# A change to a kernel

A Trainium2 kernel in raw Bass. Each change is traced through the code before it is run; then its result is given, and at the end why.

## The inputs

The reference program's inputs, by name, type and shape:

~~~text
x: float32 [4, 512, 128]
ctx_1024: float32 [4, 154, 128]
mask_Bx1xSxS2_ik1: int32 [4, 1, 512, 154]
L0_attn_Wk: float32 [128, 128]
L0_attn_Wq: float32 [128, 128]
L0_attn_Wv: float32 [128, 128]
L0_xattn_wq: float32 [128, 128]
L0_xattn_bq: float32 [128]
L0_xattn_wk: float32 [128, 128]
L0_xattn_bk: float32 [128]
L0_xattn_wv: float32 [128, 128]
L0_xattn_bv: float32 [128]
L0_xattn_wo: float32 [128, 128]
L0_xattn_bo: float32 [128]
L0_ffn_Wq: float32 [128, 128]
L0_ffn_bq: float32 [128]
L0_ffn_Wk: float32 [128, 128]
L0_ffn_bk: float32 [128]
L0_ffn_Wv: float32 [128, 128]
L0_ffn_bv: float32 [128]
L0_ffn_Wo: float32 [128, 128]
L0_ffn_bo: float32 [128]
L0_ffn_Wg: float32 [128, 8]
L0_ffn_bg: float32 [8]
L0_ffn_W1: float32 [8, 128, 512]
L0_ffn_b1: float32 [8, 512]
L0_ffn_W2: float32 [8, 512, 128]
L0_ffn_b2: float32 [8, 128]
L0_ffn_g1: float32 [128]
L0_ffn_be1: float32 [128]
L0_ffn_g2: float32 [128]
L0_ffn_be2: float32 [128]
~~~

## The kernel

This version passes the check below. Parts that the changes do not touch are left out, as marked.

~~~python
from contextlib import ExitStack
import numpy as np
import concourse.bass as bass
from concourse import mybir
F32 = mybir.dt.float32
F32R = mybir.dt.float32r
BF16 = mybir.dt.bfloat16
I32 = mybir.dt.int32
ALU = mybir.AluOpType
ACT = mybir.ActivationFunctionType
AX = mybir.AxisListType
P = 128
B = 4
S = 512
T = S // P
D = 128
H = 16
DH = D // H
HG = 4
G = H // HG
BLK = P // HG
KC = 154
KT0 = KC - P
NE = 8
FF = 512
FC = FF // P
NJ = NE * FC
EPS = 1e-5
NEG = -1e30
SCALE_A = float(1.0 / np.sqrt(np.float32(D)))
SCALE_H = float(1.0 / np.sqrt(np.float32(DH)))
ROW_B1 = 0
ROW_XBQ, ROW_XBK, ROW_FBQ, ROW_FBK, ROW_G1, ROW_BE1 = range(NJ, NJ + 6)
NROWS = NJ + 6
COL_FBQR, COL_FBKR = NROWS, NROWS + 1
VEC_XBV, VEC_XBO, VEC_FBV, VEC_FBO, VEC_G2, VEC_BE2 = range(6)
def shape_constants():
    eye = np.eye(P, dtype=np.float32)
    tri = np.where(np.arange(P)[None, :] > np.arange(P)[:, None], np.float32(NEG), np.float32(0))
    sel = np.zeros((4, P, G, P), np.float32)
    for which, slots in enumerate(((1, 2), (3,), (1, 3), (2,))):
        for g in range(G):
            for hh in range(HG):
                for j in slots:
                    for d in range(DH):
                        sel[which, (HG * g + hh) * DH + d, g, BLK * hh + DH * j + d] = 1
    rep = np.zeros((P, P), np.float32)
    for hh in range(HG):
        for k in range(KT0):
            rep[k, BLK * hh + k] = 1
    rot = np.zeros((P, P), np.float32)
    half = DH // 2
    for h in range(H):
        for d in range(half):
            rot[h * DH + half + d, h * DH + d] = -1
            rot[h * DH + d, h * DH + half + d] = 1
    inv = (1.0 / np.power(np.float32(10000.0), np.arange(0, DH, 2, dtype=np.float32) / np.float32(DH))).astype(np.float32)
    freqs = np.arange(S, dtype=np.float32)[:, None] * inv[None, :]
    emb = np.concatenate([freqs, freqs], axis=-1).astype(np.float32)
    cos = np.tile(np.cos(emb).T, (H, 1)).astype(np.float32)
    sin = np.tile(np.sin(emb).T, (H, 1)).astype(np.float32)
    misc = np.zeros((P, 64), np.float32)
    misc[:, 0:T] = -0.5
    misc[::BLK, 4] = 1.0
    misc[:, 8:8 + T * NE] = np.tile(NE - np.arange(NE), T)[None, :]
    return dict(eye=eye, tri=tri, sel=sel, rep=rep, rot=rot, cos=cos, sin=sin, misc=misc)
class Own:
    def __init__(self, eng, sem):
        self.eng, self.sem, self.n = eng, sem, 0
    def inc(self, ins):
        self.n += 1
        return ins.then_inc(self.sem, 1)
    def wait(self):
        if self.n:
            self.eng.wait_ge(self.sem, self.n)
H_BANKS, Y_BANK = (6, 5), 7
NEXP = 2 * G * T
PAIRS = ((0, 1), (4, 5), (2, 3))
UNITS = [(t, g) for t in range(T) for g in range(G)]
RING = 3
RING_ORDER = [(0, t, hh) for t in range(T) for hh in range(HG)]
for _g in range(G):
    _next = [(_g + 1, t, hh) for t in range(T) for hh in range(HG) if _g + 1 < G]
    RING_ORDER += _next[:2] + [(_g,)] + _next[2:]
ST_BANKS = (3, 4, 5, 3, 4, 5, 6, 7)
N_FRONT_LOADS = 6
N_LOADS = 16 + 6 + 7
MOE_GAPS = (("w0", 2), ("w1", 2), ("w2", 2), ("w3", 3), ("w4", 2), ("w5a", 2), ("w5b", 2), ("w6", 1), ("w7", 0),
            ("o0", 1), ("o1", 1), ("o2", 1), ("o3", 1),
            ("ta", 1), ("tb", 2), ("tc", 2), ("td", 2), ("te", 1), ("tf", 0),
            ("x0", 1), ("x1", 1), ("x2", 1), ("x3", 1), ("xq", 0))
MOE_FLUSH = ("w7", "o3", "xq")
X_GAPS = ("x0", "x1", "x2", "x3", "xq")
X_GAP_AT = {3: "x0", 7: "x1", 11: "x2", 15: "x3"}
ONE_H_BANK = ("o0", "o1", "o2", "o3", "x0", "x1", "x2", "x3")
def gap_chunks(label):
    n = 0
    for name, count in MOE_GAPS:
        if name == label:
            return range(n, n + count)
        n += count
    assert label == "all" and n == NJ, (label, n)
    return range(NJ)
def gap_downs(label):
    if label == "all":
        return range(NJ)
    done = 0
    for name, count in MOE_GAPS:
        n = gap_chunks(name).stop
        upto = n if name in MOE_FLUSH else max(n - 1, done)
        if name == label:
            return range(done, upto)
        done = upto
def gap_experts(label):
    return [j // FC for j in gap_downs(label) if j % FC == FC - 1]
def h_bank(j):
    for label in ONE_H_BANK:
        if j in gap_chunks(label):
            return H_BANKS[0]
    return H_BANKS[j % 2]
def h_free(j):
    return max([i + 1 for i in range(j) if h_bank(i) == h_bank(j)], default=0)
EXPERTS_BEFORE_F = gap_chunks("o3").stop // FC
assert EXPERTS_BEFORE_F * FC == gap_chunks("o3").stop
def s1_bank(g, t, hh):
    return RING_ORDER.index((g, t, hh)) % RING
def q2_bank(g):
    return RING_ORDER.index((g,)) % RING
def build(nc, x, ctx_in, mask, w, consts, comb_dram, out):
    stack = ExitStack()
    with stack:
        def sb(name, shape, dt=F32):
            return stack.enter_context(nc.sbuf_tensor(name, shape, dt))
        def sem(name):
            return stack.enter_context(nc.semaphore(name))
        eye = sb("eye", [P, P])
        eye_r = sb("eye_r", [P, P], F32R)
        eye_b = sb("eye_b", [P, P], BF16)
        tri_b = sb("tri_b", [P, P], BF16)
        sel_r = sb("sel_r", [P, 4, G, P], F32R)
        rep_b = sb("rep_b", [P, P], BF16)
        cos = sb("cos", [P, S])
        sin = sb("sin", [P, S])
        misc = sb("misc", [P, 64])
        exponent = misc[:, 0:T]
        ones_row = misc[:, 4:5]
        rank = misc[:, 8:8 + T * NE].rearrange("p (t e) -> p t e", t=T)
        euler = sb("euler", [P, T])
        wa = sb("wa", [P, 3, D])
        wx = sb("wx", [P, 4, D])
        wf = sb("wf", [P, 4, D])
        wfr = sb("wfr", [P, 2, D])
        wg = sb("wg", [P, NE])
        w1 = sb("w1", [P, NE, FF])
        w2 = sb("w2", [P, NJ, D])
        b2 = sb("b2", [NE, D])
        cols = sb("cols", [P, NROWS + 2])
        vecs = sb("vecs", [P, 6, D])
        bg = sb("bg", [P, NE])
        xin = sb("xin", [P, T, D])
        ctx = sb("ctx", [P, 2, D])
        msk = sb("msk", [P, T, KC], I32)
        stats = sb("stats", [P, 5, T, 6])
        lnw = sb("lnw", [P, 5, 5, T])
        mean = sb("mean", [P, 5, T])
        ve = sb("ve", [P, 5, T])
        rstd = sb("rstd", [P, 5, T])
        hat1 = sb("hat1", [P, T, D])
        hat3 = sb("hat3", [P, T, D])
        hatT = sb("hatT", [P, S])
        hatT0 = sb("hatT0", [P, S])
        kTa = sb("kTa", [P, S])
        qTa = sb("qTa", [P, S])
        va = sb("va", [P, T, D])
        nma = sb("nma", [P, T])
        nmas = sb("nmas", [P, T])
        rsa = sb("rsa", [P, T])
        ria = sb("ria", [P, T])
        xa = sb("xa", [P, T, D])
        xab = sb("xab", [P, T, D])
        ctxT = sb("ctxT", [P, KC])
        mb = sb("mb", [P, T, KC], BF16)
        mT = sb("mT", [P, S], BF16)
        mTt = sb("mTt", [BLK, S], BF16)
        kbd = sb("kbd", [P, G, HG, KC], F32R)
        ktail = sb("ktail", [P, G, P], F32R)
        vx = sb("vx", [P, H, BLK])
        vxt = sb("vxt", [P, G, P])
        pxt = sb("pxt", [P, 2, S])
        khi = sb("khi", [P, S], F32R)
        klo = sb("klo", [P, S], F32R)
        qhi = sb("qhi", [P, S], F32R)
        qlo = sb("qlo", [P, S], F32R)
        kst = sb("kst", [P, G, S], F32R)
        qst = sb("qst", [P, G, S], F32R)
        q2st = sb("q2st", [P, G, S], F32R)
        nm = sb("nm", [P, T, G, P], F32R)
        px = sb("px", [P, 2, HG, S])
        pa, pTa = px[:, 0], px[:, 1]
        rope_t, rope_f = px[:, 0], px[:, 1, 0:2]
        rep, rot = px[:, 1, 0, 0:P], px[:, 1, 0, P:2 * P]
        tri, rows = px[:, 1, 1, 0:P], px[0:NROWS, 1, 1, P:2 * P]
        ot = sb("ot", [P, G, S])
        sel = ot[:].rearrange("p w (g q) -> p w g q", g=G)
        rs = sb("rs", [P, T, H])
        on = sb("on", [P, T, D])
        onT = sb("onT", [P, S])
        x2 = sb("x2", [P, T, D])
        x2b = sb("x2b", [P, 2, T, D])
        vf = sb("vf", [P, T, H, BLK])
        x1T = sb("x1T", [P, 2, S])
        gt = sb("gt", [P, 10, T, NE])
        gs = sb("gs", [P, 9, T])
        comb = sb("comb", [P, T, NE])
        combT = sb("combT", [NE, S])
        combB = sb("combB", [P, S])
        hT = sb("hT", [P, 2, S])
        ys = sb("ys", [P, S])
        rT = sb("rT", [P, S])
        outb = sb("outb", [P, T, D])
        banks = stack.enter_context(nc.psum_tensor("banks", [P, 8, 512], F32))
        bank = [banks[:, i, :] for i in range(8)]
        k = {name: sem(name) for name in (
            "front_loaded", "loaded", "casts", "zeroed", "rows_turned", "bias_cols", "rot_cols", "setup_done",
            "x_loaded", "ctx_loaded", "mask_loaded", "experts_loaded",
            "ln_var0", "ln_var1", "ln_var2", "ln_var3", "ln_var4",
            "ln_rstd0", "ln_rstd1", "ln_rstd2", "ln_rstd3", "ln_rstd4",
            "ln_hat0", "ln_hat1", "ln_hat2", "ln_hat3",
            "ln_turned0", "ln_turned1", "ln_turned2", "ln_turned3", "ln_T0", "ln_T1", "ln_T2", "ln_T3",
            "a_kq", "a_vp", "a_k", "a_q", "a_v", "a_scores", "a_max", "a_probs", "a_turned", "a_probsT", "a_out",
            "a_done", "xab_ready",
            "c_turned", "ctxT_ready", "mb_ready", "m_turned", "mT_ready", "x_kv", "x_khi", "x_klo", "x_v",
            "x_kst_mm", "x_ktail", "x_kbd_act", "x_kbd_dve", "x_qproj", "x_qhi", "x_qlo", "x_qst_mm", "x_qst",
            "x_s1", "x_max", "x_q2_mm", "x_q2_act", "x_q2_dve", "x_s2", "x_exp", "x_st", "x_expt", "x_av", "x_ot",
            "o_turned", "on_ready", "on_turned", "onT_ready", "o_proj", "x2b_ready", "hat3b_ready",
            "f_proj", "f_vp", "f_rope", "f_full", "f_hi", "f_lo", "f_v", "f_st_mm", "f_qst0", "f_st", "f_s1", "f_max",
            "f_q2_mm", "f_q2", "f_s2", "f_exp", "f_av", "f_ot", "f_ot3",
            "g_logits", "g_biased", "g_shift", "g_exp", "g_comb", "g_turned", "combT_ready", "comb_stored", "comb_loaded",
            "h_ready", "h_act", "y_part", "y_scaled", "rT_added", "r_turned", "end_hat", "end_scaled",
            "out_ready", "out_stored", "dve_own",
        )}
        block = stack.enter_context(nc.Block())
        def bc(v):
            return vecs[:, v, :].unsqueeze(1).to_broadcast([P, T, D])
        def blk(hh):
            return slice(BLK * hh, BLK * (hh + 1))
        A_BANKS = (1, 1, 2, 0)
        XQ_BANKS = (1, 2, 4, 5)
        XQ2_BANKS = (4, 5, 2, 3)
        X_SUM_BANKS = (3, 3, 3, 0)
        X_HEAD_BANKS = (4, 1, 2, 3)
        def a_scores(t):
            first = P if t == 1 else 0
            return bank[A_BANKS[t]][:, first:first + (t + 1) * P]
        def diagonal(hh):
            return kbd[blk(hh), :, hh, :].rearrange("p (b g) k -> p b g k", b=2)
        def key_stacks(hh):
            return banks[blk(hh), 1:3, 0:2 * KC].rearrange("p b (g k) -> p b g k", g=2)
        @block.sync
        def _(sp):
            front_loads = [
                (eye[:], consts["eye"]), (tri, consts["tri"]), (misc[:], consts["misc"]),
                (wa[:, 0, :], w["L0_attn_Wk"]), (wa[:, 1, :], w["L0_attn_Wq"]), (wa[:, 2, :], w["L0_attn_Wv"]),
            ]
            loads = [
                (sel, consts["sel"].rearrange("w p g q -> p w g q")),
                (rep, consts["rep"]), (rot, consts["rot"]),
                (cos[:], consts["cos"]), (sin[:], consts["sin"]),
                (wx[:, 0, :], w["L0_xattn_wq"]), (wx[:, 1, :], w["L0_xattn_wk"]),
                (wx[:, 2, :], w["L0_xattn_wv"]), (wx[:, 3, :], w["L0_xattn_wo"]),
                (wf[:, 0, :], w["L0_ffn_Wq"]), (wf[:, 1, :], w["L0_ffn_Wk"]),
                (wf[:, 2, :], w["L0_ffn_Wv"]), (wf[:, 3, :], w["L0_ffn_Wo"]),
                (wg[:], w["L0_ffn_Wg"]), (b2[:], w["L0_ffn_b2"]),
                (rows[ROW_B1:NJ, :], w["L0_ffn_b1"].rearrange("e (c p) -> (e c) p", p=P)),
            ]
            for r, n in ((ROW_XBQ, "L0_xattn_bq"), (ROW_XBK, "L0_xattn_bk"), (ROW_FBQ, "L0_ffn_bq"),
                         (ROW_FBK, "L0_ffn_bk"), (ROW_G1, "L0_ffn_g1"), (ROW_BE1, "L0_ffn_be1")):
                loads.append((rows[r:r + 1, :], w[n].rearrange("(a d) -> a d", a=1)))
            for v, n in ((VEC_XBV, "L0_xattn_bv"), (VEC_XBO, "L0_xattn_bo"), (VEC_FBV, "L0_ffn_bv"),
                         (VEC_FBO, "L0_ffn_bo"), (VEC_G2, "L0_ffn_g2"), (VEC_BE2, "L0_ffn_be2")):
                loads.append((vecs[:, v, :], w[n].partition_broadcast(P)))
            loads.append((bg[:], w["L0_ffn_bg"].partition_broadcast(P)))
            expert_loads = [
                (w1[:], w["L0_ffn_W1"].rearrange("e d f -> d e f")),
                (w2[:], w["L0_ffn_W2"].rearrange("e (c p) d -> p (e c) d", p=P)),
            ]
            assert len(loads) == N_LOADS
            def load_x(b):
                sp.dma_start(xin[:], x[b].rearrange("(t p) d -> p t d", p=P)).then_inc(k["x_loaded"], 16)
            def load_ctx(b):
                sp.dma_start(ctx[:, 0, :], ctx_in[b, 0:P, :]).then_inc(k["ctx_loaded"], 16)
                sp.dma_start(ctx[0:KT0, 1, :], ctx_in[b, P:KC, :]).then_inc(k["ctx_loaded"], 16)
            def load_mask(b):
                sp.dma_start(msk[:], mask[b, 0].rearrange("(t p) k -> p t k", p=P)).then_inc(k["mask_loaded"], 16)
            def load_batch(b):
                if b < B:
                    sp.wait_ge(k["a_done"], b)
                    load_x(b)
                    sp.wait_ge(k["c_turned"], b)
                    load_ctx(b)
                    sp.wait_ge(k["mb_ready"], b)
                    load_mask(b)
            def load_comb(p, e):
                if NE * p + e:
                    sp.wait_ge(k["y_scaled"], NE * p + e)
                sp.dma_start(combB[:], comb_dram[p, e].partition_broadcast(P)).then_inc(k["comb_loaded"], 16)
# ... lines 307 to 329 left out
        def _(pool):
# ... lines 331 to 340 left out
            def rstd_of(n, b):
                pool.wait_ge(k[f"ln_var{n}"], b + 1)
                pool.tensor_tensor(rstd[:, n, :], ve[:, n, :], exponent, ALU.pow).then_inc(k[f"ln_rstd{n}"], 1)
# ... lines 344 to 357 left out
            def tail(p):
                n = p + 1
                add_experts(p - 1, "ta")
                if n < B:
                    rstd_of(1, n)
                    pool.tensor_tensor(xab[:], xa[:], bc(VEC_XBO), ALU.add).then_inc(k["xab_ready"], 1)
                add_experts(p - 1, "tb")
                add_experts(p - 1, "tc")
                if p >= 0:
                    rstd_of(3, p)
                add_experts(p - 1, "td")
                add_experts(p - 1, "te")
                add_experts(p - 1, "tf")
            def gate_exp(p):
                pool.wait_ge(k["g_shift"], p + 1)
                pool.tensor_tensor(gs[:, 6, :], euler[:], gs[:, 5, :], ALU.pow).then_inc(k["g_exp"], 1)
            def end(p):
                pool.wait_ge(k["end_hat"], T * (p + 1))
                pool.tensor_tensor(outb[:], outb[:], bc(VEC_G2), ALU.mult).then_inc(k["end_scaled"], 1)
                pool.wait_ge(k["end_scaled"], p + 1)
                pool.tensor_tensor(outb[:], outb[:], x2b[:, p % 2], ALU.add).then_inc(k["out_ready"], 1)
            def finish(p):
                rstd_of(4, p)
                end(p)
            def cross(n):
# ... lines 383 to 397 left out
                pool.tensor_tensor(hat3[:], hat3[:], bc(VEC_FBO), ALU.add).then_inc(k["hat3b_ready"], 1)
                for label in ("w4", "w5a", "w5b", "w6", "w7", "o0", "o1", "o2", "o3"):
                    add_experts(p, label)
            rstd_of(0, 0)
# ... lines 402 to 413 left out
        def _(act):
            def gelus(p, label):
                if p < 0:
                    return
                for j in gap_chunks(label):
                    act.wait_ge(k["h_ready"], NJ * p + j + 1)
                    if j >= 2:
                        act.wait_ge(k["y_part"], NJ * p + j - 1)
                    elif p:
                        act.wait_ge(k["y_part"], NJ * p)
                    act.activation(hT[:, j % 2, :], bank[h_bank(j)], ACT.Gelu,
                                   bias=cols[:, ROW_B1 + j:ROW_B1 + j + 1]).then_inc(k["h_act"], 1)
            def a_exps(n):
                if n:
                    act.wait_ge(k["f_av"], T * G * n - 1)
                for t in range(T):
                    act.wait_ge(k["a_max"], T * n + max(t, 1) + 1)
                    width = (t + 1) * P
                    act.activation(pa[:, t, 0:width], a_scores(t), ACT.Exp, bias=nmas[:, t:t + 1],
                                   scale=SCALE_A, accum_out=rsa[:, t:t + 1]).then_inc(k["a_probs"], 1)
            def a_probs_turned(n):
                if n:
                    act.wait_ge(k["f_av"], T * G * n)
                for t in range(T):
                    act.wait_ge(k["a_turned"], T * n + max(t, 1) + 1)
                    act.activation(pTa[:, t, 0:(t + 1) * P], a_scores(t), ACT.Copy).then_inc(k["a_probsT"], 1)
            def tail(p):
                n = p + 1
                after, ahead = p >= 0, n < B
                if ahead:
                    a_exps(n)
                    a_probs_turned(n)
                gelus(p - 1, "ta")
                gelus(p - 1, "tb")
                if after:
                    act.wait_ge(k["on_turned"], 2 * p + 2)
# ... lines 450 to 457 left out
                if ahead:
                    act.wait_ge(k["x_kv"], n + 1)
                    act.activation(khi[:, 0:KC], bank[0][:, 0:KC], ACT.Identity,
                                   bias=cols[:, ROW_XBK:ROW_XBK + 1]).then_inc(k["x_khi"], 1)
                gelus(p - 1, "td")
                if ahead:
                    act.wait_ge(k["x_kst_mm"], n + 1)
# ... lines 465 to 468 left out
                    act.activation(hatT[:], bank[4], ACT.Copy).then_inc(k["ln_T1"], 1)
                gelus(p - 1, "te")
                if ahead:
                    act.wait_ge(k["x_qproj"], n + 1)
                    act.activation(qhi[:], bank[0], ACT.Identity, bias=cols[:, ROW_XBQ:ROW_XBQ + 1]).then_inc(k["x_qhi"], 1)
                if after:
                    act.wait_ge(k["ln_turned3"], p + 1)
                    act.activation(x1T[:, p % 2, :], bank[3], ACT.Identity, bias=cols[:, ROW_BE1:ROW_BE1 + 1],
                                   scale=cols[:, ROW_G1:ROW_G1 + 1]).then_inc(k["ln_T3"], 1)
                gelus(p - 1, "tf")
                if ahead:
                    for g in (0, 2):
                        act.wait_ge(k["x_qst_mm"], G * n + g + 1)
                        act.activation(qst[:, g, :], bank[XQ_BANKS[g]], ACT.Copy).then_inc(k["x_qst"], 1)
            def comb_turned(p):
                act.wait_ge(k["g_turned"], p + 1)
                if p:
                    act.wait_ge(k["comb_stored"], 16 * p)
                act.activation(combT[:], bank[H_BANKS[0]][0:NE, :], ACT.Copy).then_inc(k["combT_ready"], 1)
            def cross(n):
                p = n - 1
# ... lines 490 to 523 left out
            def self_attention(b):
                def copy_stacks(g):
                    act.wait_ge(k["f_st_mm"], 2 * (G * b + g) + 1)
                    act.activation(qst[:, g, :], bank[ST_BANKS[2 * g]], ACT.Copy).then_inc(k["f_st"], 1)
                    act.wait_ge(k["f_st_mm"], 2 * (G * b + g) + 2)
                    act.activation(kst[:, g, :], bank[ST_BANKS[2 * g + 1]], ACT.Identity, bias=ones_row).then_inc(k["f_st"], 1)
                def copy_q2(g):
                    act.wait_ge(k["f_q2_mm"], G * b + g + 1)
                    act.activation(q2st[:, g, :], bank[q2_bank(g)], ACT.Copy).then_inc(k["f_q2"], 1)
                gelus(b - 1, "o0")
                gelus(b - 1, "o1")
                copy_stacks(1)
                copy_stacks(2)
                gelus(b - 1, "o2")
                gelus(b - 1, "o3")
                copy_q2(0)
                copy_stacks(3)
# ... lines 541 to 563 left out
        def _(dve):
# ... lines 565 to 568 left out
            def ln_stats(n, src):
                for t in range(T):
                    own.inc(dve.bn_stats(stats[:, n, t, :], src[:, t, :]))
            def ln_moments(n):
                own.wait()
                own.inc(dve.tensor_tensor(lnw[:, n, 0, :], stats[:, n, :, 1], stats[:, n, :, 4], ALU.add))
                own.inc(dve.tensor_tensor(lnw[:, n, 1, :], stats[:, n, :, 1], stats[:, n, :, 4], ALU.subtract))
                own.inc(dve.tensor_tensor(lnw[:, n, 2, :], stats[:, n, :, 2], stats[:, n, :, 5], ALU.add))
                own.wait()
                own.inc(dve.tensor_tensor(lnw[:, n, 3, :], lnw[:, n, 1, :], lnw[:, n, 1, :], ALU.mult))
                own.inc(dve.tensor_scalar(lnw[:, n, 4, :], lnw[:, n, 2, :], 1.0 / D, EPS, ALU.mult, ALU.add))
                own.inc(dve.tensor_scalar(mean[:, n, :], lnw[:, n, 0, :], 0.5, None, ALU.mult))
                own.wait()
                dve.scalar_tensor_tensor(ve[:, n, :], lnw[:, n, 3, :], 0.25, lnw[:, n, 4, :], ALU.mult,
                                         ALU.add).then_inc(k[f"ln_var{n}"], 1)
            def ln_rows(n, b, src, dst, ready):
                dve.wait_ge(k[f"ln_rstd{n}"], b + 1)
                for t in range(T):
                    dve.tensor_scalar(dst[:, t, :], src[:, t, :], mean[:, n, t:t + 1], rstd[:, n, t:t + 1],
                                      ALU.subtract, ALU.mult).then_inc(ready, 1)
            def scale_experts(p, label):
                if p < 0:
                    return
                for e in gap_experts(label):
                    dve.wait_ge(k["y_part"], NJ * p + FC * (e + 1))
                    dve.wait_ge(k["comb_loaded"], 16 * (NE * p + e + 1))
                    if p or e:
                        dve.wait_ge(k["rT_added"], NE * p + e)
                    dve.tensor_tensor(ys[:], bank[Y_BANK], combB[:], ALU.mult).then_inc(k["y_scaled"], 1)
            def normalise_heads(t, b, i, heads_bank):
                dve.wait_ge(k["o_turned"], T * (2 * b + i) + t + 1)
                heads = bank[heads_bank].rearrange("p (h c) -> p h c", c=BLK)
                own.inc(dve.reciprocal(rs[:, t, :].unsqueeze(2), heads[:, :, DH:DH + 1]))
                own.wait()
                dve.tensor_tensor(on[:, t, :].rearrange("p (h d) -> p h d", d=DH), heads[:, :, 0:DH],
                                  rs[:, t, :].unsqueeze(2).to_broadcast([P, H, DH]), ALU.mult).then_inc(k["on_ready"], 1)
            def front_copies(b):
                dve.wait_ge(k["ln_turned0"], b + 1)
                dve.tensor_copy(hatT0[:], bank[0]).then_inc(k["ln_T0"], 1)
                dve.wait_ge(k["a_kq"], 2 * b + 1)
                dve.tensor_copy(kTa[:], bank[1]).then_inc(k["a_k"], 1)
                dve.wait_ge(k["a_kq"], 2 * b + 2)
                dve.tensor_copy(qTa[:], bank[2]).then_inc(k["a_q"], 1)
                dve.wait_ge(k["a_vp"], b + 1)
                dve.tensor_copy(va[:].rearrange("p t d -> p (t d)"), bank[0]).then_inc(k["a_v"], 1)
            def front_maxima(b):
                for t in range(T):
                    dve.wait_ge(k["a_scores"], T * b + max(t, 1) + 1)
                    own.inc(dve.tensor_reduce(nma[:, t:t + 1], a_scores(t), AX.X, ALU.max, negate=True))
                    own.wait()
                    dve.tensor_scalar(nmas[:, t:t + 1], nma[:, t:t + 1], SCALE_A, None, ALU.mult).then_inc(k["a_max"], 1)
            def mask_bias(b):
                dve.wait_ge(k["mask_loaded"], 16 * (b + 1))
                dve.tensor_scalar(mb[:], msk[:], 0.0, NEG, ALU.is_equal, ALU.mult).then_inc(k["mb_ready"], 1)
            def tail(p):
# ... lines 624 to 628 left out
                if ahead:
                    dve.wait_ge(k["a_probs"], T * n + T)
                    own.inc(dve.reciprocal(ria[:], rsa[:]))
                scale_experts(p - 1, "ta")
                if after:
                    normalise_heads(0, p, 1, 4)
# ... lines 635 to 645 left out
                if ahead:
                    dve.wait_ge(k["a_done"], n + 1)
                    ln_stats(1, xa)
                    ln_moments(1)
                scale_experts(p - 1, "tb")
                scale_experts(p - 1, "tc")
                if after:
# ... lines 653 to 677 left out
                if ahead:
                    dve.wait_ge(k["x_kst_mm"], n + 1)
                    for hh in (1, 3):
                        dve.tensor_scalar(diagonal(hh), key_stacks(hh), ones_row[blk(hh), :], None,
                                          ALU.add).then_inc(k["x_kbd_dve"], 1)
                scale_experts(p - 1, "td")
                scale_experts(p - 1, "te")
                if ahead:
                    dve.wait_ge(k["x_qhi"], n + 1)
                    dve.scalar_tensor_tensor(qlo[:], bank[0], cols[:, ROW_XBQ:ROW_XBQ + 1], qhi[:],
                                             ALU.add, ALU.subtract).then_inc(k["x_qlo"], 1)
                scale_experts(p - 1, "tf")
                if ahead:
                    for g in (1, 3):
# ... lines 692 to 695 left out
            def per_token(i):
                return gs[:, i, :].unsqueeze(2).to_broadcast([P, T, NE])
# ... lines 698 to 741 left out
            def end_step(p, i):
                rows_in = bank[Y_BANK].rearrange("p (t d) -> p t d", t=T)
                if i == 0:
                    dve.wait_ge(k["r_turned"], p + 1)
                    ln_stats(4, rows_in)
                elif i == 1:
                    ln_moments(4)
                else:
                    if p:
                        dve.wait_ge(k["out_stored"], 16 * p)
                    ln_rows(4, p, rows_in, outb, k["end_hat"])
            def cross(n):
# ... lines 754 to 768 left out
                for hh in range(HG):
                    dve.tensor_copy(ktail[blk(hh), :, BLK * hh:BLK * hh + KT0],
                                    kbd[blk(hh), :, hh, P:KC]).then_inc(k["x_ktail"], 1)
                scale_experts(p - 1, "xq")
                if n + 1 < B:
                    dve.wait_ge(k["x_loaded"], 16 * (n + 2))
# ... lines 775 to 818 left out
                scale_experts(p, "w6")
                scale_experts(p, "w7")
            def self_attention(b):
                def row_maxima(g, t):
                    for hh in range(HG):
                        dve.wait_ge(k["f_s1"], H * T * b + (g * T + t) * HG + hh + 1)
                        dve.tensor_reduce(nm[:, t, g, BLK * hh:BLK * hh + 1], bank[s1_bank(g, t, hh)],
                                          AX.X, ALU.max, negate=True).then_inc(k["f_max"], 1)
                for t in range(T):
                    row_maxima(0, t)
                for label in ("o0", "o1", "o2", "o3"):
                    scale_experts(b - 1, label)
                row_maxima(1, 0)
# ... lines 832 to 893 left out
        def _(pe):
            pe.wait_ge(k["front_loaded"], 16 * N_FRONT_LOADS)
            def keep_warm(n, i):
                for _ in range(n):
                    pe.matmul(bank[i], eye_r[:], sel_r[:, 0].rearrange("p g q -> p (g q)"), start=True, stop=True)
            def up(p, j):
                e, c = divmod(j, FC)
                if j:
                    pe.wait_ge(k["h_act"], NJ * p + h_free(j))
                else:
                    if p:
                        pe.wait_ge(k["h_act"], NJ * p)
                    pe.wait_ge(k["ln_T3"], p + 1)
                    pe.wait_ge(k["combT_ready"], p + 1)
                    pe.wait_ge(k["experts_loaded"], 32)
                pe.matmul(bank[h_bank(j)], w1[:, e, c * P:(c + 1) * P], x1T[:, p % 2, :], start=True,
                          stop=True).then_inc(k["h_ready"], 1)
            def down(p, j):
                e, c = divmod(j, FC)
                if c == 0:
                    if e:
                        pe.wait_ge(k["y_scaled"], NE * p + e)
                    elif p:
                        pe.wait_ge(k["end_hat"], T * p)
                pe.wait_ge(k["h_act"], NJ * p + j + 1)
                pe.matmul(bank[Y_BANK], w2[:, FC * e + c, :], hT[:, j % 2, :], start=(c == 0),
                          stop=(c == FC - 1)).then_inc(k["y_part"], 1)
            def experts(p, label):
                if p < 0:
                    keep_warm(4 * len(gap_chunks(label)), H_BANKS[0])
                    return
                downs = gap_downs(label)
                for j in gap_chunks(label):
                    up(p, j)
                    if j - 1 in downs:
                        down(p, j - 1)
                if downs and (label in MOE_FLUSH or label == "all"):
                    down(p, downs[-1])
            def turn_rows(n, b, src, i):
                for t in range(T):
                    pe.wait_ge(k[f"ln_hat{n}"], T * b + t + 1)
                    ins = pe.transpose(bank[i][:, t * P:(t + 1) * P], src[:, t, :], eye[:])
                ins.then_inc(k[f"ln_turned{n}"], 1)
            def turn_heads(t, i):
                for g in range(G):
                    ins = pe.transpose(bank[i][:, g * P:(g + 1) * P], ot[:, g, t * P:(t + 1) * P], eye[:])
                ins.then_inc(k["o_turned"], 1)
            def turn_normalised(b, half, i):
                for t in range(T):
                    pe.wait_ge(k["on_ready"], T * (2 * b + half) + t + 1)
                    ins = pe.transpose(bank[i][:, t * P:(t + 1) * P], on[:, t, :], eye[:])
                ins.then_inc(k["on_turned"], 1)
            def project_heads(b, half, wo, i):
                pe.wait_ge(k["onT_ready"], 2 * b + half + 1)
                for t in range(T):
                    ins = pe.matmul(bank[i][:, t * D:(t + 1) * D], onT[:, t * P:(t + 1) * P], wo, start=True, stop=True)
                ins.then_inc(k["o_proj"], 1)
            def front_keys_queries(b):
                pe.wait_ge(k["ln_T0"], b + 1)
                for i in range(2):
                    pe.matmul(bank[1 + i], wa[:, i, :], hatT0[:], start=True, stop=True).then_inc(k["a_kq"], 1)
            def front_values(b):
                for t in range(T):
                    ins = pe.matmul(bank[0][:, t * D:(t + 1) * D], hatT0[:, t * P:(t + 1) * P], wa[:, 2, :], start=True, stop=True)
                ins.then_inc(k["a_vp"], 1)
            def front_scores(b):
                pe.wait_ge(k["a_k"], b + 1)
                pe.wait_ge(k["a_q"], b + 1)
                for t in range(T):
                    if t == 3:
                        pe.wait_ge(k["a_v"], b + 1)
                    dst = a_scores(t)
                    n = (t + 1) * P
                    pe.matmul(dst, qTa[:, t * P:(t + 1) * P], kTa[:, 0:n], start=True, stop=True)
                    pe.matmul(dst[:, t * P:n], eye_b[:], tri_b[:], start=False, stop=True,
                              skip_group_check=True).then_inc(k["a_scores"], 1)
            def a_turn(n):
                for t in range(T):
                    pe.wait_ge(k["a_probs"], T * n + max(t, 1) + 1)
                    dst = a_scores(t)
                    for c in range(t + 1):
                        ins = pe.transpose(dst[:, c * P:(c + 1) * P], pa[:, t, c * P:(c + 1) * P], eye[:])
                    ins.then_inc(k["a_turned"], 1)
            def a_sums(n):
                for t in range(T):
                    pe.wait_ge(k["a_probsT"], T * n + max(t, 1) + 1)
                    for c in range(t + 1):
                        ins = pe.matmul(bank[1][:, t * D:(t + 1) * D], pTa[:, t, c * P:(c + 1) * P], va[:, c, :],
                                        start=(c == 0), stop=(c == t))
                ins.then_inc(k["a_out"], 1)
            def x_turn(n):
                pe.wait_ge(k["ctx_loaded"], 32 * (n + 1))
                pe.transpose(bank[0][:, 0:P], ctx[:, 0, :], eye[:])
                pe.transpose(bank[0][:, P:KC], ctx[0:KT0, 1, :], eye[0:KT0, 0:KT0]).then_inc(k["c_turned"], 1)
                pe.wait_ge(k["mb_ready"], n + 1)
                turned = bank[2].bitcast(BF16)
                for t in range(T):
                    pe.transpose(turned[:, t * P:(t + 1) * P], mb[:, t, 0:P], eye_b[:])
                    ins = pe.transpose(turned[0:KT0, S + t * P:S + (t + 1) * P], mb[:, t, P:KC], eye_b[:])
                ins.then_inc(k["m_turned"], 1)
            def x_keys_values(n):
                pe.wait_ge(k["ctxT_ready"], n + 1)
                pe.matmul(bank[0][:, 0:KC], wx[:, 1, :], ctxT[:], start=True, stop=True)
                pe.matmul(bank[0][:, 160:160 + D], ctxT[:, 0:P], wx[:, 2, :], start=True, stop=True)
                for hh in range(HG):
                    ins = pe.matmul(bank[0][BLK * hh:BLK * hh + KT0, 288:288 + G * DH], ctxT[:, P:KC],
                                    wx[:, 2, :].rearrange("p (g c) -> p g c", g=G)[:, :, hh * DH:(hh + 1) * DH],
                                    start=True, stop=True)
                ins.then_inc(k["x_kv"], 1)
            def x_key_stacks(n):
                pe.wait_ge(k["x_klo"], n + 1)
                pe.wait_ge(k["a_done"], n + 1)
                pe.wait_ge(k["mT_ready"], 2 * (n + 1))
                for g in range(G):
                    dst = bank[1 + g // 2][:, (g % 2) * KC:(g % 2 + 1) * KC]
                    pe.matmul(dst, sel_r[:, 2, g, :], khi[:, 0:KC], start=True, stop=False)
                    ins = pe.matmul(dst, sel_r[:, 3, g, :], klo[:, 0:KC], start=False, stop=True)
                ins.then_inc(k["x_kst_mm"], 1)
            def x_query_stacks(n):
                pe.wait_ge(k["x_qlo"], n + 1)
                pe.wait_ge(k["x_kbd_act"], 2 * (n + 1))
                pe.wait_ge(k["x_kbd_dve"], 2 * (n + 1))
                for g in range(G):
                    dst = bank[XQ_BANKS[g]]
                    pe.matmul(dst, sel_r[:, 0, g, :], qhi[:], start=True, stop=False)
                    pe.matmul(dst, sel_r[:, 1, g, :], qlo[:], start=False, stop=True).then_inc(k["x_qst_mm"], 1)
            def gate_logits(p):
                pe.wait_ge(k["ln_T3"], p + 1)
                for t in range(T):
                    ins = pe.matmul(bank[3][:, t * NE:(t + 1) * NE], x1T[:, p % 2, t * P:(t + 1) * P], wg[:], start=True, stop=True)
                ins.then_inc(k["g_logits"], 1)
            def turn_comb(p, i):
                pe.wait_ge(k["g_comb"], p + 1)
                for t in range(T):
                    ins = pe.transpose(bank[i][0:NE, t * P:(t + 1) * P], comb[:, t, :], eye[:])
                ins.then_inc(k["g_turned"], 1)
# ... lines 1030 to 1052 left out
            def tail(p):
                n = p + 1
                after, ahead = p >= 0, n < B
                if ahead:
                    a_turn(n)
                if after:
                    pe.wait_ge(k["f_exp"], NEXP * (p + 1))
                experts(p - 1, "ta")
                if after:
                    pe.wait_ge(k["f_ot"], (G - 1) * (p + 1))
                    pe.wait_ge(k["f_ot3"], p + 1)
                    turn_heads(0, 4)
                    turn_heads(1, 3)
                if ahead:
                    a_sums(n)
                if after:
                    pe.wait_ge(k["on_ready"], T * (2 * p + 1) + 1)
                    turn_heads(2, 4)
                    pe.wait_ge(k["on_ready"], T * (2 * p + 1) + 2)
                    turn_heads(3, 3)
                experts(p - 1, "tb")
                if after:
                    pe.wait_ge(k["on_ready"], T * (2 * p + 1) + 3)
                    turn_normalised(p, 1, 4)
                if ahead:
                    x_turn(n)
                experts(p - 1, "tc")
                if after:
                    project_heads(p, 1, wf[:, 3, :], 3)
                if ahead:
                    x_keys_values(n)
                experts(p - 1, "td")
                if ahead:
                    x_key_stacks(n)
                    turn_rows(1, n, hat1, 4)
                experts(p - 1, "te")
                if ahead:
                    pe.wait_ge(k["ln_T1"], n + 1)
                    pe.wait_ge(k["x_v"], (1 + HG) * (n + 1))
                    pe.matmul(bank[0], wx[:, 0, :], hatT[:], start=True, stop=True).then_inc(k["x_qproj"], 1)
                if after:
                    turn_rows(3, p, on, 3)
                experts(p - 1, "tf")
                if ahead:
                    x_query_stacks(n)
                if after:
                    gate_logits(p)
            def cross(n):
                p = n - 1
                pe.wait_ge(k["x_qst"], G * (n + 1))
                for u, (t, g) in enumerate(UNITS):
                    a, c = PAIRS[u % 3]
                    if u == 2 and p >= 0:
                        pe.wait_ge(k["g_biased"], p + 1)
                    if u >= 3:
                        pe.wait_ge(k["x_max"], len(UNITS) * n + u - 2)
                    for i in (a, c):
                        pe.matmul(bank[i][:, 0:2 * KC], eye_b[:], mb[:, t, :].unsqueeze(1).to_broadcast([P, 2, KC]),
                                  start=True, stop=False, skip_group_check=True)
                    for h, i in enumerate((a, c)):
                        ins = pe.matmul(bank[i][:, 0:2 * KC], qst[:, g, t * P:(t + 1) * P], kbd[:, g, 2 * h:2 * h + 2, :],
                                        start=False, stop=True, skip_group_check=True)
                    ins.then_inc(k["x_s1"], 1)
                    if u in X_GAP_AT:
                        experts(p - 1, X_GAP_AT[u])
                for g in range(G):
                    if g % 2 == 0:
                        pe.wait_ge(k["x_max"], len(UNITS) * n + (14, 15)[g // 2])
                    pe.matmul(bank[XQ2_BANKS[g]], eye_r[:], qst[:, g, :], start=True, stop=False, skip_group_check=True)
                experts(p - 1, "xq")
                pe.wait_ge(k["x_max"], len(UNITS) * (n + 1))
                for g in range(G):
                    for t in range(T):
                        ins = pe.matmul(bank[XQ2_BANKS[g]][:, t * P:(t + 1) * P], nm[:, t, g, :], eye_r[:], start=False,
                                        stop=(t == T - 1), skip_group_check=True)
                    ins.then_inc(k["x_q2_mm"], 1)
                def x_sums(g):
                    pe.wait_ge(k["x_exp"], 2 * (G * n + g + 1))
                    pe.wait_ge(k["x_expt"], G * n + g + 1)
                    acc = bank[X_SUM_BANKS[g]]
                    if g == 0:
                        pe.wait_ge(k["x_q2_dve"], 3 * n + 3)
                    elif g < G - 1:
                        pe.wait_ge(k["x_ot"], G * n + g)
                    for hh in range(HG):
                        pe.matmul(acc[blk(hh), :], vx[:, HG * g + hh, :], px[:, g % 2, hh, :], start=True,
                                  stop=False, skip_group_check=True)
                    pe.matmul(acc, vxt[:, g, :], pxt[:, g % 2, :], start=False, stop=True,
                              skip_group_check=True).then_inc(k["x_av"], 1)
                for g in range(G):
                    for i in range(2):
                        if g:
                            pe.wait_ge(k["x_exp"], 2 * (G * n + g - 1) + i + 1)
                        elif i:
                            pe.wait_ge(k["x_q2_dve"], 3 * n + 1)
                        pair = PAIRS[i]
                        for q in range(2):
                            pe.matmul(bank[pair[q]], eye_b[:], mT[:], start=True, stop=False, skip_group_check=True)
                        if g == 0:
                            pe.wait_ge(k["x_q2_act"], n + 1)
                        else:
                            pe.wait_ge(k["x_q2_dve"], 3 * n + g)
                        for q in range(2):
                            ins = pe.matmul(bank[pair[q]], kbd[:, g, 2 * i + q, 0:P], q2st[:, g, :], start=False,
                                            stop=True, skip_group_check=True)
                        ins.then_inc(k["x_s2"], 1)
                    if g:
                        pe.wait_ge(k["x_expt"], G * n + g)
                    else:
                        pe.wait_ge(k["x_ktail"], HG * (n + 1))
                        pe.wait_ge(k["x_q2_dve"], 3 * n + 2)
                    pe.matmul(bank[2], rep_b[0:BLK, :], mTt[:], start=True, stop=False, skip_group_check=True)
                    pe.matmul(bank[2], ktail[:, g, :], q2st[:, g, :], start=False, stop=True,
                              skip_group_check=True).then_inc(k["x_st"], 1)
                    if g:
                        x_sums(g - 1)
                    if g == 1 and p >= 1:
                        end_rows(p - 1)
                if p >= 0:
                    turn_comb(p, H_BANKS[0])
                x_sums(G - 1)
                experts(p, "w0")
                pe.wait_ge(k["x_ot"], G * (n + 1))
                for t in range(T):
                    turn_heads(t, X_HEAD_BANKS[t])
                experts(p, "w1")
                turn_normalised(n, 0, 0)
                experts(p, "w2")
                project_heads(n, 0, wx[:, 3, :], 4)
                experts(p, "w3")
                turn_rows(2, n, hat3, 0)
                experts(p, "w4")
                pe.wait_ge(k["ln_T2"], n + 1)
                for i in range(2):
                    pe.matmul(bank[1 + 2 * i], wf[:, i, :], hatT[:], start=True, stop=True).then_inc(k["f_proj"], 1)
                    pe.matmul(bank[2 + 2 * i], wfr[:, i, :], hatT[:], start=True, stop=True).then_inc(k["f_proj"], 1)
                experts(p, "w5a")
                experts(p, "w5b")
                experts(p, "w6")
                pe.wait_ge(k["f_lo"], 2 * n + 2)
                for i in range(4):
                    stack_part(n, 0, i)
                experts(p, "w7")
            def stack_part(b, g, i):
                ins = pe.matmul(bank[ST_BANKS[2 * g + i // 2]], sel_r[:, i, g, :], (qhi, qlo, khi, klo)[i][:],
                                start=(i % 2 == 0), stop=(i % 2 == 1))
                if i % 2:
                    ins.then_inc(k["f_st_mm"], 1)
            def self_attention(b):
                def wait_slot(c):
                    if c >= RING:
                        step = RING_ORDER[c - RING]
                        if len(step) == 1:
                            pe.wait_ge(k["f_q2"], G * b + step[0] + 1)
                        else:
                            g, t, hh = step
                            pe.wait_ge(k["f_max"], H * T * b + (g * T + t) * HG + hh + 1)
                def s1(g, t, hh):
                    wait_slot(RING_ORDER.index((g, t, hh)))
                    pe.matmul(bank[s1_bank(g, t, hh)], qst[blk(hh), g, t * P:(t + 1) * P], kst[blk(hh), g, :],
                              start=True, stop=True).then_inc(k["f_s1"], 1)
                def q2(g):
                    wait_slot(RING_ORDER.index((g,)))
                    pe.wait_ge(k["f_max"], H * T * b + (g + 1) * H)
                    dst = bank[q2_bank(g)]
                    keep_warm(1, q2_bank(g))
                    pe.matmul(dst, eye_r[:], qst[:, g, :], start=True, stop=False, skip_group_check=True)
                    for t in range(T):
                        ins = pe.matmul(dst[:, t * P:(t + 1) * P], nm[:, t, g, :], eye_r[:], start=False,
                                        stop=(t == T - 1), skip_group_check=True)
                    ins.then_inc(k["f_q2_mm"], 1)
                def s2(g, c, i):
                    m = (g * T + c) * 2 + i
                    if m >= 2:
                        pe.wait_ge(k["f_exp"], NEXP * b + m - 1)
                    if i == 0 and (g < G - 1 or b == B - 1):
                        keep_warm(1, 4)
                    for q in range(2):
                        hh = 2 * i + q
                        ins = pe.matmul(bank[4 + hh], kst[blk(hh), g, c * P:(c + 1) * P], q2st[blk(hh), g, :],
                                        start=True, stop=True)
                    ins.then_inc(k["f_s2"], 1)
                def sums_of(m):
                    g, c = divmod(m, T)
                    pe.wait_ge(k["f_exp"], NEXP * b + 2 * (m + 1))
                    if c == 0 and g:
                        pe.wait_ge(k["f_ot"], (G - 1) * b + g)
                    for hh in range(HG):
                        ins = pe.matmul(bank[3][blk(hh), :], vf[:, c, HG * g + hh, :], px[:, c % 2, hh, :],
                                        start=(c == 0), stop=(c == T - 1), skip_group_check=True)
                    ins.then_inc(k["f_av"], 1)
                pe.wait_ge(k["f_st"], (2 * G - 1) * b + 1)
                pe.wait_ge(k["f_qst0"], b + 1)
                for t in range(T):
                    for i in range(2):
                        s1(0, t, 2 * i)
                        s1(0, t, 2 * i + 1)
                        if t in (1, 2):
                            if t == 2:
                                pe.wait_ge(k["f_st"], (2 * G - 1) * b + i + 1)
                            stack_part(b, t, 2 * i)
                            stack_part(b, t, 2 * i + 1)
                        else:
                            experts(b - 1, ("o0", "o1", "o2", "o3")[i + 2 * (t == 3)])
                pe.wait_ge(k["f_st"], (2 * G - 1) * b + 3)
                s1(1, 0, 0)
                s1(1, 0, 1)
                q2(0)
                s1(1, 0, 2)
                s1(1, 0, 3)
                if b:
                    pe.wait_ge(k["y_scaled"], NE * (b - 1) + EXPERTS_BEFORE_F)
                for i in range(4):
                    stack_part(b, 3, i)
                pe.wait_ge(k["f_st"], (2 * G - 1) * b + 5)
                for g in range(G):
                    pe.wait_ge(k["f_q2"], G * b + g + 1)
                    for c in range(T):
                        ga, ta = divmod((g + 1) * T + c + 1, T)
                        for i in range(2):
                            if i and g * T + c == 0:
                                pe.wait_ge(k["f_st"], (2 * G - 1) * (b + 1))
                            s2(g, c, i)
                            if i:
                                if g * T + c == 1:
                                    pe.wait_ge(k["f_v"], b + 1)
                                if g * T + c:
                                    sums_of(g * T + c - 1)
                            if ga < G:
                                s1(ga, ta, 2 * i)
                                s1(ga, ta, 2 * i + 1)
                            if c == T - 1 and i == 0 and g + 1 < G:
                                q2(g + 1)
                            if g * T + c == 0:
                                for t in (2 * i, 2 * i + 1):
                                    ins = pe.matmul(bank[3][:, t * D:(t + 1) * D], hatT[:, t * P:(t + 1) * P],
                                                    wf[:, 2, :], start=True, stop=True)
                                if i:
                                    ins.then_inc(k["f_vp"], 1)
                        if g == G - 1 and b + 1 < B:
                            if c == 0:
                                pe.wait_ge(k["f_max"], H * T * (b + 1))
                                turn_rows(0, b + 1, hat1, 0)
                            elif c == 1:
                                front_keys_queries(b + 1)
                            elif c == 2:
                                front_values(b + 1)
                            else:
                                front_scores(b + 1)
                sums_of(G * T - 1)
            turn_rows(0, 0, hat1, 0)
            front_keys_queries(0)
            front_values(0)
            pe.wait_ge(k["casts"], 3)
            front_scores(0)
            pe.wait_ge(k["loaded"], 16 * N_LOADS)
            pe.transpose(bank[3][:, 0:NROWS], rows, eye[0:NROWS, 0:NROWS]).then_inc(k["rows_turned"], 1)
            pe.wait_ge(k["bias_cols"], 1)
            for i in range(2):
                ins = pe.matmul(bank[4][:, i:i + 1], rot, cols[:, ROW_FBQ + i:ROW_FBQ + i + 1], start=True, stop=True)
            ins.then_inc(k["rot_cols"], 1)
            pe.wait_ge(k["setup_done"], 1)
            tail(-1)
            for n in range(B):
                cross(n)
                self_attention(n)
                tail(n)
            for label in X_GAPS:
                experts(B - 2, label)
            end_rows(B - 2)
            turn_comb(B - 1, H_BANKS[0])
            experts(B - 1, "all")
            end_rows(B - 1)
_WEIGHTS = [
    "L0_attn_Wk", "L0_attn_Wq", "L0_attn_Wv", "L0_xattn_wq", "L0_xattn_bq", "L0_xattn_wk", "L0_xattn_bk",
    "L0_xattn_wv", "L0_xattn_bv", "L0_xattn_wo", "L0_xattn_bo", "L0_ffn_Wq", "L0_ffn_bq", "L0_ffn_Wk",
    "L0_ffn_bk", "L0_ffn_Wv", "L0_ffn_bv", "L0_ffn_Wo", "L0_ffn_bo", "L0_ffn_Wg", "L0_ffn_bg", "L0_ffn_W1",
    "L0_ffn_b1", "L0_ffn_W2", "L0_ffn_b2", "L0_ffn_g1", "L0_ffn_be1", "L0_ffn_g2", "L0_ffn_be2",
]
def kernel(**inputs):
    import concourse.bacc as _bacc
    from concourse import mybir as _mybir
    from concourse.bass_utils import run_bass_kernel_spmd as _run
    nc = _bacc.Bacc("TRN2", target_bir_lowering=False, num_devices=1)
    arrays = {}
    def given(name, a):
        a = np.ascontiguousarray(a)
        arrays[f"in_{name}"] = a
        return nc.dram_tensor(f"in_{name}", a.shape, _mybir.dt.from_np(a.dtype), kind="ExternalInput").ap()
    x = given("x", inputs["x"])
    ctx = given("ctx_1024", inputs["ctx_1024"])
    mask = given("mask", inputs["mask_Bx1xSxS2_ik1"])
    w = {n: given(n, inputs[n]) for n in _WEIGHTS}
    consts = {n: given(f"const_{n}", a) for n, a in shape_constants().items()}
    comb = nc.dram_tensor("gate_weights", (B, NE, S), F32, kind="Internal").ap()
    out = nc.dram_tensor("out_0", (B, S, D), F32, kind="ExternalOutput").ap()
    build(nc, x, ctx, mask, w, consts, comb, out)
    r = _run(nc, [arrays], core_ids=[0])
    return r.results[0]["out_0"]
~~~

## The check

Each version is built for the chip and then run in the instruction-level simulator with its race detector on. The run must end, and the outputs must be finite and agree with the reference within bounds. A version can fail by a data race, a semaphore race, a deadlock, NaN or inf, wrong values, a read of memory that it has not written, or a refusal by the build. The simulator fills memory that was never written with NaN and refuses most reads of bytes that still belong to an earlier tile.

## Change 1, to the kernel above

~~~diff
--- before.py
+++ after.py
@@ -86,10 +86,10 @@
 N_FRONT_LOADS = 6
 N_LOADS = 16 + 6 + 7
 MOE_GAPS = (("w0", 2), ("w1", 2), ("w2", 2), ("w3", 3), ("w4", 2), ("w5a", 2), ("w5b", 2), ("w6", 1), ("w7", 0),
-            ("o0", 1), ("o1", 1), ("o2", 1), ("o3", 1),
-            ("ta", 1), ("tb", 2), ("tc", 2), ("td", 2), ("te", 1), ("tf", 0),
+            ("o0", 0), ("o1", 0), ("o2", 0), ("o3", 0),
+            ("ta", 2), ("tb", 3), ("tc", 2), ("td", 3), ("te", 2), ("tf", 0),
             ("x0", 1), ("x1", 1), ("x2", 1), ("x3", 1), ("xq", 0))
-MOE_FLUSH = ("w7", "o3", "xq")
+MOE_FLUSH = ("w7", "xq")
 X_GAPS = ("x0", "x1", "x2", "x3", "xq")
 X_GAP_AT = {3: "x0", 7: "x1", 11: "x2", 15: "x3"}
 ONE_H_BANK = ("o0", "o1", "o2", "o3", "x0", "x1", "x2", "x3")
@@ -1253,7 +1253,7 @@
                             stack_part(b, t, 2 * i)
                             stack_part(b, t, 2 * i + 1)
                         else:
-                            experts(b - 1, ("o0", "o1", "o2", "o3")[i + 2 * (t == 3)])
+                            keep_warm(2, H_BANKS[0])
                 pe.wait_ge(k["f_st"], (2 * G - 1) * b + 3)
                 s1(1, 0, 0)
                 s1(1, 0, 1)
~~~

### Trace

1. The hunks, in order.
- `MOE_GAPS`: o0 to o3 go from 1 to 0, ta 1→2, tb 2→3, td 2→3, te 1→2. This moves `up`, `down`, `gelus`, `scale_experts` and `add_experts`. It touches banks 5, 6 and 7, `hT`, and `h_ready`, `h_act`, `y_part`, `y_scaled`.
- `MOE_FLUSH` loses "o3", which changes `gap_downs`.
- In PE `self_attention`, `experts(b - 1, "o…")` becomes `keep_warm(2, H_BANKS[0])`, which writes bank 6. The waits inside `up` and `down` leave with it.

2. The tables by hand. The counts are 16 through w7, then 0, then 2+3+2+3+2 = 12, then 4, so 32 = `NJ`. `EXPERTS_BEFORE_F` = 16 // 4 = 4 (it was 5), and 4·4 = 16 meets the assert.
- Chunks: ta 16–17, tb 18–20, tc 21–22, td 23–25, te 26–27, x0 to x3 28–31.
- Downs: w7 15; the o gaps none, as `max(15, 16)` = 16; ta 16; tb 17–19; tc 20–21; td 22–24; te 25–26; x0 27; xq 31.
- `gap_experts`: w7 e3, tb e4, td e5, x0 e6, xq e7. Before the change e4 fell in o3 and e5 in tc.
- `h_bank(j)` for 16 to 27 is 6 for even j and 5 for odd j.

3. Can the new `keep_warm` write bank 6 while ScalarE reads it? For b = 0 the old line already ran `keep_warm` there. For b ≥ 1 the last reader is the Gelu of chunk 14. `cross` ends with `experts(p, "w7")`, whose `down(p, 15)` does `pe.wait_ge(k["h_act"], NJ * p + j + 1)` = NJ·p+16. That count includes chunk 14, so the read has finished. The operands `eye_r` and `sel_r` are unchanged, and the output is 512 fp32 columns, one bank. The next writer is `stack_part(b, 3, 0)` with `start=True`; the Trainium skill ("TensorE: Matmul & The Clock Gate") states that matmuls start and end in program order.

4. Is bank 7 free for `stack_part(b, 3, 2)`? The wait is `y_scaled ≥ NE * (b - 1) + 4`. The last down before it is 15, and `scale_experts(p, "w7")` reads e3 and gives the fourth increment. The count matches.

5. Gap ta in `tail(1)`, experts of batch 0. `up(0, 16)` writes bank 6, `up(0, 17)` bank 5 and `down(0, 16)` bank 7, all banks of `s2`. All three follow `pe.wait_ge(k["f_exp"], NEXP * (p + 1))` = 64. `down(0, 16)` waits `y_scaled ≥ 4`, met at w7, and `h_act ≥ 17`. ScalarE gives that after `a_probs_turned(2)`, which needs only `a_turn(2)` and `f_av ≥ 32`, both earlier on PE.

6. Gaps tb and tc. Downs 17, 18 and 19 wait `h_act` 18, 19 and 20. Gelus 18, 19 and 20 wait `y_part` 17, 18 and 19, each from a down that does not depend on that Gelu. VectorE `scale_experts(0, "tb")` waits `y_part ≥ 20`, from down 19 in PE's tb. `down(0, 20)` in tc has c = 0, e = 5 and waits `y_scaled ≥ 5`, from that scale. The printed lines form no cycle here. The SP order of `load_comb`, the body of `add_experts` and VectorE lines 635 to 645 are left out.

7. Gap td in `tail(1)`, with n = 2 and `ahead` true. PE issues up 23, down 22, up 24, down 23, up 25, and then down 24, since 24 lies in `range(22, 25)`. For j = 24, `divmod` gives e = 6, c = 0, so PE runs `pe.wait_ge(k["y_scaled"], NE * p + e)` = 6. Which instruction gives the sixth increment? The scales so far are e0 to e3 through w7 and e4 in tb, so the count is 5. `gap_experts("tc")` is empty, as downs 20 and 21 have j % 4 ≠ 3. The sixth is e5, in `scale_experts(p - 1, "td")`.

On VectorE that call stands after `dve.wait_ge(k["x_kst_mm"], n + 1)` = 3. The only printed increment of `x_kst_mm` is in `x_key_stacks(n)`, and PE calls it after `experts(p - 1, "td")`. It stands at 2, from `tail(-1)` and `tail(0)`. PE waits on `y_scaled ≥ 6`, VectorE waits on `x_kst_mm ≥ 3`, and each increment lies behind the other engine's wait. In the passing code e5 was scaled in tc, ahead of that VectorE wait.

8. Earlier trips. `tail(-1)` and `tail(0)` have p − 1 < 0, so `experts` only runs `keep_warm` on bank 6, with larger counts and no waits. `tail(2)` would repeat the cycle. `tail(3)` has `ahead` false and would avoid it, but lies beyond `tail(1)`.

9. Remaining places. In te, down 25 and 26 have c ≠ 0. The last chunk in bank 5 is 27; its Gelu precedes the `x_qhi` activation on ScalarE, and `x_query_stacks` writes bank 5 behind `x_qlo`, which waits on `x_qhi`. Chunks 28 to 31 keep their tables.

10. Weighing. The new accesses to banks 5, 6 and 7 are closed by the `h_act`, `y_scaled` and `f_exp` waits. The cycle of step 7 rests on printed lines and holds on every schedule. The run is expected to hang in `tail(1)` at `down(0, 24)`.

Verdict before the run: it deadlocks (chance of passing: 2 in 100).

### Result

The version deadlocked.

~~~text
DeadlockException: Deadlock detected!
simulate(): machine quiescent with 10 timeline(s) still parked — deadlock:
  Core 0: DVE waits for PE, PE waits for DVE.
  Core 0: DVE is stuck at I-2465 (TensorScalarPtr, kernel.py:681): x_kst_mm (Sem156) is 2 and must be >= 3. PE I-5380 (Matmult, kernel.py:1010) would add 1, but comes 10 instructions after I-5368, where PE is stuck; 1 more instruction would add to it.
  Core 0: PE is stuck at I-5368 (EventSemaphore, just before kernel.py:919): y_scaled (Sem214) is 5 and must be >= 6. DVE I-2470 (TensorTensor, kernel.py:597) would add 1, but comes 3 instructions after I-2465, where DVE is stuck; 26 more instructions would add to it.
  Core 0: SP is stuck at I-129 (DMACopy, kernel.py:306): y_scaled (Sem214) is 5 and must be >= 6. DVE I-2470 (TensorTensor, kernel.py:597) would add 1, but comes 3 instructions after I-2465, where DVE is stuck; 26 more instructions would add to it.
  Core 0: ACT is stuck at I-875 (Activation, kernel.py:466): x_kst_mm (Sem156) is 2 and must be >= 3. PE I-5380 (Matmult, kernel.py:1010) would add 1, but comes 10 instructions after I-5368, where PE is stuck; 1 more instruction would add to it.
  Core 0: PL is stuck at
~~~

## Trying a fix

Step 7 found this fault: PE stops before line 919 with `y_scaled` at 5, needing 6 for `down(0, 24)`; VectorE stops at line 681 with `x_kst_mm` at 2, needing 3. The repair puts VectorE's td scale ahead of that wait, matching PE's order and keeping the new table.

~~~diff
--- before.py
+++ after.py
@@ -676,4 +676,5 @@
                 if after:
                     ln_rows(3, p, hat3, on, k["ln_hat3"])
+                scale_experts(p - 1, "td")
                 if ahead:
                     dve.wait_ge(k["x_kst_mm"], n + 1)
@@ -681,5 +682,4 @@
                         dve.tensor_scalar(diagonal(hh), key_stacks(hh), ones_row[blk(hh), :], None,
                                           ALU.add).then_inc(k["x_kbd_dve"], 1)
-                scale_experts(p - 1, "td")
                 scale_experts(p - 1, "te")
                 if ahead:
~~~

Expert 5's scale then needs `y_part` from `down(0, 23)`, which PE issues before `down(0, 24)`, and `rT_added` from expert 4, scaled in tb. Its `comb_loaded` is likely met, since SP already waits for `y_scaled` 6. Gelus 23 to 25 precede ScalarE's `x_kst_mm` wait, so td can end before `x_key_stacks`. No count changes. The remaining risk is a second fault in the omitted Pool or SP lines, after this point, which looks small. Chance of passing: 88 in 100.

The patched version passed the check.

The pass confirms that moving one call on VectorE lets the run end with correct outputs and no race reported; the patched version was not run on a chip. It cures the fault and keeps the whole new table. It gives up no overlap under this table: the two `diagonal(hh)` instructions on VectorE need `x_kst_mm`, which TensorE raises only after `down(p - 1, 24)`, and that down already waits for the scale of expert 5. That expert's `comb_loaded` rested on left-out SP lines, and the pass bears the guess out.

## Why change 1 failed

The rule comes from the code: while VectorE's td scale stands behind its `x_kst_mm` wait, the closing down of one expert and the opening down of the next cannot both lie in TensorE's td. The original kernel had down 24 in td too, but down 23 fell in tc, so expert 5 was scaled ahead of that wait. A chip would hang too (not run): the Trainium skill ("Debugging Trainium Hangs") lists unsatisfiable semaphore waits as a cause of hangs.

The trace in hindsight. Step 7 decided it, and it holds. Step 6 rested partly on left-out lines (`load_comb` order, `add_experts`, VectorE's `tail`). The result settles that doubt for the first trip: TensorE passed ta, tb and tc before it stopped, and the patched version ran through all of them. Step 3's last reader of bank 6 was taken from printed ScalarE lines, with part of `cross` left out; the patched version keeps that `keep_warm` and raised no race in the simulator. The trace named no second fault, and the pass showed none.

To carry over. When a change to a schedule table moves work between gaps that several engines walk through, recompute in which gap each counted wait and its matching increment now land. Then check, for each wait, that the increment it needs does not sit, directly or through other engines, behind a second wait whose own increment comes after the first wait in the first engine's stream.
